# A change to a kernel

A Trainium2 kernel in Tile for eight cores. Each change is traced through the code before it is run; then its result is given, and at the end why.

## The inputs

From the reference program:

~~~python
kernel_name = 'mk_xattn_ffn_d1_seqx_r4_7cc1a6'
~~~

The reference program's inputs, by name, type and shape, before any split over the cores:

~~~text
x: bfloat16 [4, 1024, 256]
ctx_1024: bfloat16 [4, 77, 256]
L0_xattn_w_q: bfloat16 [256, 256]
L0_xattn_b_q: bfloat16 [256]
L0_xattn_w_kv: bfloat16 [512, 256]
L0_xattn_b_kv: bfloat16 [512]
L0_xattn_w_out: bfloat16 [256, 256]
L0_xattn_b_out: bfloat16 [256]
L0_ffn_wg: bfloat16 [256, 8]
L0_ffn_fc1_w: bfloat16 [8, 1024, 256]
L0_ffn_fc1_b: bfloat16 [8, 1024]
L0_ffn_fc2_w: bfloat16 [8, 1024, 256]
L0_ffn_fc2_b: bfloat16 [8, 256]
L0_ffn_ln_gamma: bfloat16 [256]
L0_ffn_ln_beta: bfloat16 [256]
~~~

## The kernel

This version passes the check below. Parts that the changes do not touch are left out, as marked.

~~~python
import contextlib
import numpy as np
import ml_dtypes
import concourse.bass as bass
import concourse.tile as tile
from concourse import mybir
from concourse.libnrt import PhysicalAddress, get_dma_mask_from_physical, logical_to_physical_core_id
F32 = mybir.dt.float32
BF16 = mybir.dt.bfloat16
F16 = mybir.dt.float16
I32 = mybir.dt.int32
U32 = mybir.dt.uint32
AX = mybir.AxisListType
OP = mybir.AluOpType
ACTF = mybir.ActivationFunctionType
ET = mybir.EngineType
P = 128
D = 256
T = 4
NTOK = 512
NH = 16
HD = 16
NK = 77
E = 8
HF = 1024
HC = 8
CAP = 1280.0
NSLOT = 1024
EPS_LN = 1e-5
EPS_GATE = 1.1920929e-07
GROUP = [list(range(8))]
def input_shard_spec():
    return {
        "x": (("core_a", "core_b"), "hbm", None),
# ... lines 35 to 44 stand in the diff
def kernel(tc, ins, outs):
    with contextlib.ExitStack() as st:
        _kernel(tc, ins, outs, st)
def _kernel(tc, ins, outs, st):
    nc = tc.nc
    x, ctx = ins["x"], ins["ctx_1024"]
    out = outs[0]
    def nosync(a, b):
        tc.add_manual_dep(a.ins, b.ins.name, mybir.DependencyInfo(mybir.DependencyClass.NoSync, mybir.DependencyReason.DATA), reason="order")
# ... lines 54 to 77 stand in the diff
                           np.arange(8)[None, :] * P + ar[:, None]], axis=1)
    c_f32 = _const(nc, "c_f32", f32c, F32)
    pref = (np.arange(8)[None, :] < np.arange(8)[:, None]).astype(np.float32)
    c_pref = _const(nc, "c_pref", pref, F32)
    cp = st.enter_context(tc.sbuf_pool(name="cp", bufs=1))
    wp = st.enter_context(tc.sbuf_pool(name="wp", bufs=1))
    sp = st.enter_context(tc.sbuf_pool(name="sp", bufs=1))
# ... lines 85 to 99 stand in the diff
    nc.sync.dma_start(out=wkv_n[:], in_=ins["L0_xattn_w_kv"].rearrange("(c p) i -> p c i", p=P))
    wq_n = wp.tile([P, 2, D], BF16, name="wq_n")
# ... lines 102 to 109 stand in the diff
    nc.sync.dma_start(out=wo_n[:], in_=ins["L0_xattn_w_out"].rearrange("(c p) i -> p c i", p=P))
    zero = cp.tile([P, 512], BF16, name="zero")
# ... lines 112 to 133 stand in the diff
    iota = cp.tile([P, NSLOT], F16, name="iota")
    nc.sync.dma_start(out=iota[:], in_=c_io[:, :])
    b1_bf = cp.tile([P, E, HC], BF16, name="b1_bf")
    rows = cp.tile([8, D], BF16, name="rows")
    prow = cp.tile([1, 8], F32, name="prow")
    ga_bc = cp.tile([P, D], BF16, name="ga_bc")
    be_bc = cp.tile([P, D], BF16, name="be_bc")
    w2 = wp.tile([P, E, HC, D], BF16, name="w2")
# ... lines 142 to 166 stand in the diff
        for t in (2 * h, 2 * h + 1):
            nc.vector.bn_stats(st1[:, t, :], x_sb[:, t, :])
        for t in (2 * h, 2 * h + 1):
            nc.vector.bn_aggr(mv1[:, t, :], st1[:, t, :])
        if True:
            ts = slice(2 * h, 2 * h + 2)
            nc.scalar.activation(rs1[:, ts], mv1[:, ts, 1], ACTF.Ln, bias=eps[:])
            nc.scalar.activation(rs1[:, ts], rs1[:, ts], ACTF.Exp, scale=-0.5)
    def norm1(t):
        nc.vector.tensor_scalar(xh1[:, t, :], x_sb[:, t, :], mv1[:, t, 0:1], rs1[:, t:t + 1], OP.subtract, OP.mult)
    cTp = pt_("pp", [P, 2, P], BF16, name="cTp")
    for c in range(2):
        nc.tensor.transpose(cTp[:, c, 0:NK], ctx_sb[:, c * P:(c + 1) * P], ident[0:NK, 0:NK])
    norm1(0)
    nc.vector.tensor_copy(ctxT[:, :, 0, :], cTp[:, :, 0:NK])
    wkvp = pt_("po", [P, 2, 4, P], BF16, name="wkvp")
    for ci in range(2):
        for co in range(4):
            nc.tensor.transpose(wkvp[:, ci, co, :], wkv_n[:, co, ci * P:(ci + 1) * P], ident)
    wkvs = wkvp[:].rearrange("p i a o -> p i (a o)").rearrange("p i (h two d) -> p two i h d", two=2, d=HD)
    wkvd = wkvT[:].rearrange("p i (two h d) -> p two i h d", two=2, d=HD)
# ... lines 188 to 239 stand in the diff
        wt = pt_("po", [P, HC, P], BF16, name="w1p")
        for hc in range(HC):
            nc.tensor.transpose(wt[:, hc, :], w1_n[:, hc, c * P:(c + 1) * P], ident)
        cpy = nc.scalar.copy(w1t[:, c], wt[:])
        for d in w2_loads[3:]:
            sync(d, cpy)
    def w1_send():
        with tc.collective(replica_groups=GROUP, shared_outs=[w1_all[:]], sems=1) as cc:
            (recv,) = cc.sems
            inc = cc.remote_dma_broadcast_einops(
# ... lines 250 to 311 stand in the diff
        for c in range(2):
            nc.tensor.matmul(po_[0:1, 2, :], bob[:, c:c + 1], wgc[:, c, :], start=(c == 0), stop=(c == 1))
        nc.vector.tensor_copy(wog[:], po_[:, 0:2, :])
        nc.vector.tensor_copy(bog[0:1, :], po_[0:1, 2, :])
    def wo_T():
        wt = pt_("pp", [P, 2, 2, P], BF16, name="wop")
        for ci in range(2):
# ... lines 319 to 335 stand in the diff
    mv2 = sp.tile([P, T, 2], F32, name="mv2")
# ... lines 337 to 353 stand in the diff
        nc.vector.reciprocal(rec[:], po[:, :, HD])
        val[t] = sp.tile([P, NH, HD], BF16, name="val", bufs=3)
        nc.vector.tensor_tensor(val[t][:], po[:, :, 0:HD], rec[:, :, None].to_broadcast([P, NH, HD]), OP.mult)
    def val_T(t):
        pvt = pt_("po", [P, 2, P], BF16, name="pvt")
        vflat = val[t][:].rearrange("p h d -> p (h d)")
        for c in range(2):
            nc.tensor.transpose(pvt[:, c, :], vflat[:, c * P:(c + 1) * P], ident)
        vT[t] = sp.tile([P, 2, P], BF16, name="vT", bufs=3)
        nc.scalar.copy(vT[t][:], pvt[:])
    def proj(t):
        o = pt_("pa", [P, D + E], name="px")
        pl = o[:, D:]
        for c in range(2):
            nc.tensor.matmul(pl, vT[t][:, c, :], wog[:, c, :], start=(c == 0), stop=False)
        for c in range(2):
            nc.tensor.matmul(pl, xT[:, c, t, :], wgc[:, c, :], start=False, stop=False)
        nc.tensor.matmul(pl, ones, bog[:], start=False, stop=True)
        for c in range(2):
            nc.tensor.matmul(o[:, 0:D], vT[t][:, c, :], woT[:, c].rearrange("p co o -> p (co o)"), start=(c == 0), stop=False)
        nc.tensor.matmul(o[:, 0:D], ident, x_sb[:, t, :], start=False, stop=False)
        nc.tensor.matmul(o[:, 0:D], ones, pads[:, 1, :], start=False, stop=True)
        nc.scalar.copy(x1[:, t, :], o[:, 0:D])
        return pl
    def top2(t, pl):
        nc.vector.max(top[:, t, :], pl)
        nc.vector.max_index(idx[:, t, :], top[:, t, :], pl)
    def stats(t):
        nc.vector.bn_stats(st2[:, t, :], x1[:, t, :])
        nc.vector.bn_aggr(mv2[:, t, :], st2[:, t, :])
    def rstd2(hf):
        ts = slice(2 * hf, 2 * hf + 2)
        nc.scalar.activation(rs2[:, ts], mv2[:, ts, 1], ACTF.Ln, bias=eps[:])
        nc.scalar.activation(rs2[:, ts], rs2[:, ts], ACTF.Exp, scale=-0.5)
    x1b = sp.tile([P, T, D], F32, name="x1b")
    inc = sp.tile([P, 1 + E * T], BF16, name="inc")
    xgT = sp.tile([P, 2, NSLOT + 512], BF16, name="xgT")
    ye = [sp.tile([P, 2, 512], BF16, name="ye%d" % i) for i in range(2)]
    b1c = cp.tile([P, E, HC], F32, name="b1c")
    one1 = cp.tile([1, P], F32, name="one1")
    g = nc.gpsimd
    g.memset(vfirst[:], 0.0)
    g.tensor_copy(vst[:, :, :, HD], vmask)
    g.tensor_copy(vfirst[:, 0:3, HD], vmask[:, 0, :])
    g.memset(bog[:], 0.0)
    g.memset(inc[:, 0:1], 0.0)
    g.memset(one1[:], 1.0)
    g.dma_start(out=rows[:], in_=ins["L0_ffn_fc2_b"][:, :])
    g.dma_start(out=b1_bf[:], in_=ins["L0_ffn_fc1_b"].rearrange("e (p c) -> p e c", c=HC))
    g.dma_start(out=be_bc[:], in_=ins["L0_ffn_ln_beta"][None, :].to_broadcast([P, D]))
    g.dma_start(out=ga_bc[:], in_=ins["L0_ffn_ln_gamma"][None, :].to_broadcast([P, D]))
# ... lines 405 to 445 stand in the diff
    top2(2, p2)
    p3 = proj(3)
    stats(1)
    top2(3, p3)
    rows_T()
    rstd2(0)
    for t in range(2):
        g.tensor_scalar(xh[:, t, :], x1[:, t, :], mv2[:, t, 0:1], rs2[:, t:t + 1], OP.subtract, OP.mult)
    for b in (xgT[:, :, NSLOT:], ye[0][:], ye[1][:]):
        g.memset(b, 0.0)
    g.tensor_copy(b1c[:], b1_bf[:])
    warm(2)
    front.close()
    ps = st.enter_context(tc.psum_pool(name="ps", bufs=4))
    def b1(shape, dt=F32, name="b1t"):
        return ps.tile(shape, dt, tag="b1", name=name, bufs=4)
    def b2(shape, dt=F32, name="b2t"):
        return ps.tile(shape, dt, tag="b2", name=name, bufs=2)
    mk = sp.tile([P, 2, E, T], BF16, name="mk")
    nc.vector.tensor_tensor(mk[:], idx[:, :, 0:2].rearrange("p t k -> p k t")[:, :, None, :].to_broadcast([P, 2, E, T]),
                            iota_e[:, None, :, None].to_broadcast([P, 2, E, T]), OP.is_equal)
    anyf = sp.tile([P, E, T], F32, name="anyf")
    nc.vector.tensor_tensor(anyf[:], mk[:, 0], mk[:, 1], OP.add)
    nc.vector.tensor_tensor_scan(inc[:, 1:], ones32, anyf[:].rearrange("p e t -> p (e t)"), 0.0, OP.mult, OP.add)
    pc = b1([P, 17], name="pc")
    X = inc[:, 0:33:4]
    nc.tensor.matmul(pc[:, 0:8], lom, X[:, 0:8], start=True, stop=False)
    nc.tensor.matmul(pc[:, 0:8], upm, X[:, 1:9], start=False, stop=True)
    nc.tensor.matmul(pc[:, 8:17], ones, X, start=True, stop=True)
    incl = sp.tile([P, 2, E, T], BF16, name="incl")
    nc.vector.tensor_tensor_scan(incl[:].rearrange("p k e t -> p (k e t)"), scanp, mk[:].rearrange("p k e t -> p (k e t)"),
                                 0.0, OP.mult, OP.add)
    pcc = b1([P, 32], name="pcc")
    nc.tensor.matmul(pcc[:, 0:16], upm, incl[:, :, :, T - 1], start=True, stop=True)
    nc.tensor.matmul(pcc[:, 16:32], ones, incl[:, :, :, T - 1], start=True, stop=True)
    wz = b1([P, 512], name="warm")
    for _ in range(6):
        nc.tensor.matmul(wz[:], zero[:, 0:P], zero[:], start=True, stop=True)
    stats(2)
    pos = sp.tile([P, E, T], F32, name="pos")
    nc.vector.tensor_tensor(pos[:], pc[:, 0:8, None].to_broadcast([P, E, T]), inc[:, 1:].rearrange("p (e t) -> p e t", t=T), OP.add)
    slm = sp.tile([P, 2, E, T], F32, name="slm")
    nc.vector.tensor_tensor(slm[:], mk[:], pos[:, None, :, :].to_broadcast([P, 2, E, T]), OP.mult)
    slot = sp.tile([P, 2, T], F32, name="slot")
    nc.vector.tensor_reduce(slot[:], slm[:].rearrange("p k e t -> p k t e"), AX.X, OP.add)
    nsum = sp.tile([P, T], F32, name="nsum")
    half2 = sp.tile([P, T], F32, name="half2")
    nc.vector.scalar_tensor_tensor(nsum[:], slot[:, 0], -1.0, slot[:, 1], OP.mult, OP.subtract)
    nc.vector.tensor_tensor(half2[:], slot[:, 0], slot[:, 1], OP.max)
    nc.vector.scalar_tensor_tensor(half2[:], half2[:], 2.0, nsum[:], OP.mult, OP.add)
    S = sp.tile([P, T, NSLOT], BF16, name="S")
    engs = {nc.tensor: ET.PE, nc.scalar: ET.Activation, nc.vector: ET.DVE}
    meti = sp.tile([P, 16], I32, name="meti")
    offs_f = sp.tile([P, 9], F32, name="offs_f")
    nf = sp.tile([P, 8], F32, name="nf")
    nb2 = sp.tile([P, T], F32, name="nb2")
    moves = {}
    def load_widths(eng):
        _, n = nc.values_load_multi_w_load_instructions(
            meti[0:1, 8:16], engines=[engs[eng]], min_val=1, max_val=NTOK,
            skip_runtime_bounds_check_because="each of 512 tokens picks an expert at most once")
        for e in range(E):
            moves[eng, e] = eng.move_shape([eng.shape_register(e)], [[(1, n[e])]])
    dd = {}
    def dist(t):
        dd[t] = sp.tile([P, NSLOT], F16, name="dd", bufs=2)
        if t % 2 == 0:
            nc.scalar.activation(dd[t][:], iota[:], ACTF.Abs, bias=nsum[:, t:t + 1], scale=2.0)
        else:
            nc.vector.tensor_scalar(dd[t][:], iota[:], 2.0, nsum[:, t:t + 1], OP.mult, OP.add)
            du = dd[t][:].bitcast(mybir.dt.uint16)
            nc.vector.tensor_scalar(du, du, 0x7FFF, None, OP.bitwise_and)
    def pick(t):
        nc.vector.tensor_scalar(S[:, t, :], dd[t][:], half2[:, t:t + 1], None, OP.is_equal)
    pg = [b2([P, 2, 512], name="pg") for c in range(2)]
    def gather(t, first, last):
        for half in range(2):
            for c in range(2):
                nc.tensor.matmul(pg[c][:, half, :], xh[:, t, c * P:(c + 1) * P], S[:, t, half * 512:(half + 1) * 512],
                                 start=first, stop=last)
    dist(0)
    dist(1)
    pick(1)
    stats(3)
    rstd2(1)
    nc.vector.scalar_tensor_tensor(nb2[:, 2:4], mv2[:, 2:4, 0], -1.0, rs2[:, 2:4], OP.mult, OP.mult)
    for t in range(2, 4):
        nc.scalar.activation(xh[:, t, :], x1[:, t, :], ACTF.Identity, bias=nb2[:, t:t + 1], scale=rs2[:, t:t + 1])
# ... lines 534 to 545 stand in the diff
    gather(2, False, True)
    load_widths(nc.tensor)
    mine = sp.tile([1, 16], F32, name="mine")
    every = sp.tile([1, 8, 16], F32, name="every")
    cum = sp.tile([P, 16], F32, name="cum")
    def counts():
        nc.vector.tensor_copy(cum[:], pcc[:, 0:16])
        nc.vector.tensor_copy(mine[:], pcc[0:1, 16:32])
        with tc.collective(replica_groups=GROUP, shared_outs=[every[:]], sems=1) as cc:
            (recv,) = cc.sems
# ... lines 556 to 567 stand in the diff
        sc2 = sp.tile([P, T, 2], F32, name="sc2")
        nc.vector.tensor_tensor(sc2[:], ex[:, :, 0:2], esum[:].to_broadcast([P, T, 2]), OP.mult)
        gs = sp.tile([P, T], F32, name="gs")
        nc.vector.tensor_reduce(gs[:], sc2[:], AX.X, OP.add)
        nc.vector.tensor_scalar(gs[:], gs[:], EPS_GATE, None, OP.max)
        nc.vector.reciprocal(gs[:], gs[:])
# ... lines 574 to 588 stand in the diff
        nc.scalar.copy(xgT[:, 1, hs], pg[1][:, half])
    gslot = sp.tile([P, 8], F32, name="gslot")
    adj = sp.tile([1, 3, 16], F32, name="adj")
    gd = sp.tile([P, E, T], BF16, name="gd")
    se = sp.tile([P, 8, 8], F32, name="se")
    gx = {}
    def gates_a():
        evw = sp.tile([1, 8, 16], F32, name="evw")
        ev = nc.vector.tensor_tensor(evw[:], every[:], prow[:, :, None].to_broadcast([1, 8, 16]), OP.mult)
        nosync(ev, staged[1])
        nc.vector.tensor_reduce(adj[:, 0, :], evw[:].rearrange("p r f -> p f r"), AX.X, OP.add)
        nc.vector.tensor_reduce(adj[:, 1, :], every[:].rearrange("p r f -> p f r"), AX.X, OP.add)
        nc.vector.tensor_copy(adj[:, 2, 0:8], adj[:, 0, 0:8])
        nc.vector.tensor_tensor(adj[:, 2, 8:16], adj[:, 0, 8:16], adj[:, 1, 0:8], OP.add)
        ge = sp.tile([P, 8, 9], F32, name="ge")
        nc.vector.tensor_tensor(ge[:], slotidx[:, :, None].to_broadcast([P, 8, 9]), offs_f[:, None, :].to_broadcast([P, 8, 9]), OP.is_ge)
        nc.vector.tensor_tensor(se[:], ge[:, :, 0:8], ge[:, :, 1:9], OP.subtract)
    def gates_b():
        gx["p"] = b1([P, 16], name="pad_")
        nc.tensor.matmul(gx["p"][:], one1[:], adj[:, 2, :], start=True, stop=True)
    def gates_c():
        thr = sp.tile([P, 16], F32, name="thr")
        nc.vector.scalar_tensor_tensor(thr[:], gx["p"][:], -1.0, cum[:], OP.add, OP.add)
        gl = sp.tile([P, 16, T], F32, name="gl")
        mkf = mk[:].rearrange("p k e t -> p (k e) t")
        nc.vector.tensor_tensor(gl[:], incl[:].rearrange("p k e t -> p (k e) t"), thr[:, :, None].to_broadcast([P, 16, T]), OP.add)
        nc.vector.tensor_tensor(gl[:], gl[:], mkf, OP.mult)
        loc = sp.tile([P, 2, T], F32, name="loc")
        nc.vector.tensor_reduce(loc[:], gl[:].rearrange("p (k e) t -> p k t e", k=2), AX.X, OP.add)
        nc.vector.scalar_tensor_tensor(gate[:], loc[:], CAP, gate[:], OP.is_lt, OP.mult)
        gd2 = sp.tile([P, 2, E, T], F32, name="gd2")
        nc.vector.tensor_tensor(gd2[:], mk[:], gate[:, :, None, :].to_broadcast([P, 2, E, T]), OP.mult)
        nc.vector.tensor_tensor(gd[:], gd2[:, 0], gd2[:, 1], OP.add)
    def gates_d():
        pgs = b1([P, 8, E], name="pgs")
        for j in range(8):
            for t in range(T):
                nc.tensor.matmul(pgs[:, j, :], S[:, t, j * P:(j + 1) * P], gd[:, :, t], start=(t == 0), stop=(t == T - 1))
        nc.vector.tensor_tensor(se[:], pgs[:], se[:], OP.mult)
        nc.vector.tensor_reduce(gslot[:], se[:], AX.X, OP.add)
    ST = sp.tile([P, HC, NTOK], BF16, name="ST")
    def sgt(j):
        pst = b1([P, T, P], BF16, name="pst")
        for t in range(T):
            nc.tensor.transpose(pst[:, t, :], S[:, t, j * P:(j + 1) * P], ident)
        nc.vector.tensor_copy(ST[:, j, :], pst[:].rearrange("p t q -> p (t q)"))
    yT = sp.tile([P, 2, NSLOT + 512], BF16, name="yT")
    xge = [sp.tile([P, 2, 512], BF16, name="xge%d" % i) for i in range(2)]
    hT = [sp.tile([P, HC, 512], BF16, name="hT%d" % i) for i in range(2)]
    allo = sp.tile([P, T, 8, D], BF16, name="allo", tag="big")
    last_silu = []
    def shaped(eng, ap, e):
        return ap.shape_from_register(eng.shape_register(e))
    staged = {}
    def stage(e):
        staged[e] = nc.vector.tensor_copy(xge[e % 2][:], xgT[:, :, bass.ds(offs[e], 512)])
    def fc1_pair(e, k):
        src = xgT if e == 0 else xge[e % 2]
        ph = b2([P, 2, 512], name="ph")
        for i in range(2):
            for c in range(2):
                m = nc.tensor.matmul(shaped(nc.tensor, ph[:, i, :], e), w1_all[:, e, c, 2 * k + i, :], shaped(nc.tensor, src[:, c, 0:512], e),
                                     start=(c == 0), stop=(c == 1))
                nosync(m, moves[nc.tensor, e])
        for i in range(2):
            hc = 2 * k + i
            a = nc.scalar.activation(shaped(nc.scalar, hT[e % 2][:, hc, :], e), shaped(nc.scalar, ph[:, i, :], e), ACTF.Silu,
                                     bias=b1c[:, e, hc:hc + 1])
            nosync(a, moves[nc.scalar, e])
            nosync(a, silu_set)
            last_silu[:] = [a]
    def fc2_pair(e, k, py):
        for c2 in range(2):
            for hc in (2 * k, 2 * k + 1):
                m = nc.tensor.matmul(shaped(nc.tensor, py[c2][:], e), w2[:, e, hc, c2 * P:(c2 + 1) * P],
                                     shaped(nc.tensor, hT[e % 2][:, hc, :], e), start=(hc == 0), stop=(hc == HC - 1))
# ... lines 665 to 671 stand in the diff
            else:
                v = nc.vector.tensor_scalar(shaped(nc.vector, ye[e % 2][:, c2, :], e), shaped(nc.vector, py[c2][:], e), bias, None, OP.add)
                nosync(v, moves[nc.vector, e])
        if e == E - 1:
            for c2 in range(2):
                nc.vector.tensor_copy(yT[:, c2, bass.ds(offs[e], 512)], ye[e % 2][:, c2, :])
        else:
            nc.vector.tensor_copy(yT[:, :, bass.ds(offs[e], 512)], ye[e % 2][:])
    def new_py():
        return [b1([P, 512], name="py") for _ in range(2)]
    extra = {0: [gates_a, lambda: sgt(0)], 1: [gates_b, lambda: sgt(1), lambda: sgt(2)], 2: [gates_c, lambda: sgt(3)], 3: [gates_d, lambda: sgt(4)],
             4: [lambda: sgt(5), lambda: sgt(6)], 5: [lambda: sgt(7)], 6: []}
    stage(1)
    for k in range(4):
        fc1_pair(0, k)
    for e in range(E - 1):
        if e + 2 < E:
            stage(e + 2)
        py = new_py()
        last = e + 1 == E - 1
        py7 = new_py() if last else None
        for k in range(4):
            fc1_pair(e + 1, k)
            fc2_pair(e, k, py)
            if last and k > 0:
                fc2_pair(e + 1, k - 1, py7)
        evac(e, py)
        for f in extra[e]:
            f()
    fc2_pair(E - 1, 3, py7)
    evac(E - 1, py7)
    tl = nc.scalar.preload_act_table_set("natural_log_exp_and_others")
    nosync(tl, last_silu[0])
    y = wp.tile([P, HC, D], BF16, name="y", tag="w1y")
    for q in range(4):
        pyt = b1([P, 2, D], BF16, name="pyt")
        for j in range(2):
            for c in range(2):
                nc.tensor.transpose(pyt[:, j, c * P:(c + 1) * P], yT[:, c, (q * 2 + j) * P:(q * 2 + j + 1) * P], ident)
        for j in range(2):
            jj = q * 2 + j
            if jj % 2 == 0 or jj == 7:
                nc.vector.tensor_scalar(y[:, jj, :], pyt[:, j, :], gslot[:, jj:jj + 1], None, OP.mult)
# ... lines 715 to 719 left out
    fin = sp.tile([P, T, D], BF16, name="fin")
    ov = out.rearrange("b s d -> (b s) d").rearrange("(r p t) d -> p r t d", r=8, t=T)
    pcb, tms = {}, {}
    def comb(t):
        pcb[t] = b1([P, D], name="pcb")
        for j in range(HC):
            nc.tensor.matmul(pcb[t][:], ST[:, j, t * P:(t + 1) * P], y[:, j, :], start=(j == 0), stop=False)
        nc.tensor.matmul(pcb[t][:], ident, xh[:, t, :], start=False, stop=True)
        nc.vector.bn_stats(st3[:, t, :], pcb[t][:])
        nc.vector.bn_aggr(mv3[:, t, :], st3[:, t, :])
        tl2 = nc.scalar.activation(rs3[:, t:t + 1], mv3[:, t, 1:2], ACTF.Ln, bias=eps[:])
        nosync(tl2, tl)
        nc.scalar.activation(rs3[:, t:t + 1], rs3[:, t:t + 1], ACTF.Exp, scale=-0.5)
        tms[t] = sp.tile([P, D], F32, name="tm", bufs=2)
        nc.vector.scalar_tensor_tensor(tms[t][:], pcb[t][:], mv3[:, t, 0:1], ga_bc[:], OP.subtract, OP.mult)
    for t in range(T):
        comb(t)
        nc.vector.scalar_tensor_tensor(fin[:, t, :], tms[t][:], rs3[:, t:t + 1], x1b[:, t, :], OP.mult, OP.add)
    with tc.collective(replica_groups=GROUP, shared_outs=[allo[:]], sems=T) as cc:
        for arm in tc.SwitchCoreId([ET.Pool, ET.SP], n=512):
            me = arm.logical % 8
            ph_ = [logical_to_physical_core_id(arm.logical - me + r, arm.node_id_4, trn_type="TRN2") for r in range(8)]
            pa = PhysicalAddress.from_phys(ph_[0], node_id=arm.node_id_4)
            masks = [get_dma_mask_from_physical(p_, ph_[0]) for p_ in ph_]
            for t in range(T):
                cc.remote_dma(allo[:, t, me, :], fin[:, t, :], remote_sem=cc.sems[t], pid=pa.pnc, routing_id=pa.rid,
                              dma_engine_mask=masks[me])
            if me == 0:
                for t in range(T):
                    cc.wait_inc(cc.sems[t], sum(bin(m).count("1") for m in masks), acquire=[allo[:, t]])
                for t in range(T):
                    nc.sync.dma_start(out=ov[:, :, t], in_=allo[:, t])
~~~

## The check

Each version is built for the chip and then run in the instruction-level simulator with its race detector on. The run must end, and the outputs must be finite and agree with the reference within bounds. A version can fail by a data race, a semaphore race, a deadlock, NaN or inf, wrong values, a read of memory that it has not written, or a refusal by the build. The simulator fills memory that was never written with NaN and refuses most reads of bytes that still belong to an earlier tile. Tile gives a tile its slot at its first write; tiles of one tag take their slots in the order in which the code first writes them, while other ready work may be reordered; a deadlock over slots is found when the kernel is built.

## Change 1, to the kernel above

~~~diff
--- before.py
+++ after.py
@@ -35,10 +35,12 @@
         "ctx_1024": (("core_a", "core_b"), None, None),
         "L0_ffn_fc1_w": (("core_a", "core_b", "hbm"), None, None),
     }
-RW = NK * 8
-NJ = 5
-H0 = [0, 1, 3, 4, 5]
-JR = [128, 128, 128, 128, RW - 4 * 128]
+NG = 3
+GH = [6, 6, 4]
+GW = 512
+CH = [(g, j, min(P, GH[g] * NK - j * P), 6 * g + ([0, 1, 3, 4] if g < 2 else [0, 1, 1])[j])
+      for g in range(NG) for j in range(4 if g < 2 else 3)]
+NC = len(CH)
 def _const(nc, name, arr, dt):
     np_dt = {BF16: ml_dtypes.bfloat16, F32: np.float32, F16: np.float16}[dt]
     return nc.inline_tensor(np.ascontiguousarray(arr).astype(np_dt), name=name)
@@ -54,24 +56,22 @@
     def sync(a, b):
         tc.add_manual_dep(a.ins, b.ins.name, mybir.DependencyInfo(mybir.DependencyClass.Sync, mybir.DependencyReason.DATA), reason="order")
     ar = np.arange(P)
-    blk = (ar[:, None] // HD == np.arange(8)[None, :]).astype(np.float32)
+    blk = (ar[:, None] // HD == np.arange(6)[None, :]).astype(np.float32)
     up = (ar[:, None] < ar[None, :]).astype(np.float32)
     lo = (ar[:, None] > ar[None, :]).astype(np.float32)
-    vm = np.zeros((P, NJ, 3), np.float32)
-    for j in range(NJ):
-        for r in range(P):
-            h = (j * P + r) // NK
-            if h < 8 and H0[j] <= h < H0[j] + 3:
-                vm[r, j, h - H0[j]] = 1.0
-    vm2 = np.concatenate([vm, vm], axis=1).reshape(P, -1)
+    vm = np.zeros((P, NC, 3), np.float32)
+    for n, (gi, j, r, h0) in enumerate(CH):
+        for q in range(r):
+            vm[q, n, 6 * gi + (j * P + q) // NK - h0] = 1.0
+    vm2 = vm.reshape(P, -1)
     bfc = np.concatenate([np.eye(P), blk, up, lo, np.ones((P, P)), vm2], axis=1)
     c_bf = _const(nc, "c_bf", bfc, BF16)
     NBF = bfc.shape[1]
-    selst = np.zeros((16, 2, RW), np.float32)
-    for c in range(2):
-        for r in range(RW):
-            selst[c * 8 + r // NK, c, r] = -1.0
-    c_sel = _const(nc, "c_sel", selst.reshape(16, -1), BF16)
+    selst = np.zeros((32, NG, GW), np.float32)
+    for gi in range(NG):
+        for q in range(GH[gi] * NK):
+            selst[q // NK, gi, q] = -1.0
+    c_sel = _const(nc, "c_sel", selst, BF16)
     c_io = _const(nc, "c_io", np.broadcast_to(np.arange(1, NSLOT + 1)[None, :], (P, NSLOT)), F16)
     scanpat = np.tile(np.array([0, 1, 1, 1.0]), 16)
     f32c = np.concatenate([np.broadcast_to(np.concatenate([np.arange(8), np.ones(32), scanpat])[None, :], (P, 104)),
@@ -85,15 +85,15 @@
     front = contextlib.ExitStack()
     psa = front.enter_context(tc.psum_pool(name="psa", bufs=2))
     def pt_(tag, shape, dt=F32, name="t"):
-        return psa.tile(shape, dt, tag=tag, name=name, bufs={"pa": 3, "pp": 2, "po": 2, "m": 1}[tag])
+        return psa.tile(shape, dt, tag=tag, name=name, bufs={"pa": 3, "pp": 3, "po": 2}[tag])
     st.enter_context(tc.manual_schedule(engines={ET.PE, ET.Activation, ET.DVE, ET.Pool}))
     x_sb = sp.tile([P, T, D], BF16, name="x_sb")
     xv = x[0].rearrange("(p t) d -> p t d", t=T)
-    idt = cp.tile([P, P + 8], BF16, name="idt")
-    ident, blkm = idt[:, 0:P], idt[:, P:P + 8]
+    idt = cp.tile([P, P + 6], BF16, name="idt")
+    ident, blkm = idt[:, 0:P], idt[:, P:P + 6]
     nc.sync.dma_start(out=x_sb[:, 0:2], in_=xv[:, 0:2])
     nc.scalar.dma_start(out=x_sb[:, 2:4], in_=xv[:, 2:4])
-    nc.scalar.dma_start(out=idt[:], in_=c_bf[:, 0:P + 8])
+    nc.scalar.dma_start(out=idt[:], in_=c_bf[:, 0:P + 6])
     ctx_sb = sp.tile([NK, D], BF16, name="ctx_sb")
     nc.scalar.dma_start(out=ctx_sb[:], in_=ctx[0])
     wkv_n = wp.tile([P, 4, D], BF16, name="wkv_n")
@@ -102,8 +102,8 @@
     nc.sync.dma_start(out=wq_n[:], in_=ins["L0_xattn_w_q"].rearrange("(c p) i -> p c i", p=P))
     w1_n = wp.tile([P, HC, D], BF16, name="w1_n", tag="w1y")
     nc.sync.dma_start(out=w1_n[:], in_=ins["L0_ffn_fc1_w"][0].rearrange("(p c) d -> p c d", c=HC))
-    kc = cp.tile([P, NBF - P - 8], BF16, name="kc")
-    nc.sync.dma_start(out=kc[:], in_=c_bf[:, P + 8:])
+    kc = cp.tile([P, NBF - P - 6], BF16, name="kc")
+    nc.sync.dma_start(out=kc[:], in_=c_bf[:, P + 6:])
     upm, lom, ones = (kc[:, i * P:(i + 1) * P] for i in range(3))
     vmask = kc[:, 3 * P:].rearrange("p (j h) -> p j h", h=3)
     wo_n = wp.tile([P, 2, D], BF16, name="wo_n")
@@ -112,22 +112,27 @@
     nc.vector.memset(zero[:], 0.0)
     eps = cp.tile([P, 1], F32, name="eps")
     nc.vector.memset(eps[:], EPS_LN)
-    brow = cp.tile([6, P], BF16, name="brow")
+    brow = cp.tile([3, D], BF16, name="brow")
     bkv = ins["L0_xattn_b_kv"].rearrange("(h two d) -> two h d", two=2, d=HD)
-    nc.gpsimd.dma_start(out=brow[0:2, :], in_=ins["L0_xattn_b_q"].rearrange("(c p) -> c p", p=P))
-    nc.gpsimd.dma_start(out=brow[2:4, :], in_=bkv[0].rearrange("(c h) d -> c h d", c=2))
-    nc.gpsimd.dma_start(out=brow[4:6, :], in_=ins["L0_xattn_b_out"].rearrange("(c p) -> c p", p=P))
-    sel = cp.tile([P, 2, RW], BF16, name="sel")
-    nc.vector.memset(sel[:], 0.0)
+    nc.gpsimd.dma_start(out=brow[0:1, :], in_=ins["L0_xattn_b_q"][None, :])
+    nc.gpsimd.dma_start(out=brow[1:2, :].rearrange("p (h d) -> p h d", d=HD), in_=bkv[0][None])
+    nc.gpsimd.dma_start(out=brow[2:3, :], in_=ins["L0_xattn_b_out"][None, :])
     pads = cp.tile([P, 2, D], BF16, name="pads")
     nc.vector.memset(pads[:], 0.0)
-    mpad = sp.tile([P, T, P], BF16, name="mpad")
-    nc.vector.memset(mpad[:], 0.0)
+    kbd = sp.tile([P, NG, GW], BF16, name="kbd")
+    nc.vector.memset(kbd[:], 0.0)
+    mpads = [sp.tile([P, NG, P], BF16, name="mpad%d" % i) for i in range(2)]
+    for i in range(2):
+        nc.vector.memset(mpads[i][:], 0.0)
+    qT = sp.tile([P, NG, NTOK], BF16, name="qT")
+    nc.vector.memset(qT[96:128], 0.0)
+    nc.vector.memset(qT[64:96, 2], 0.0)
+    wqT = wp.tile([P, 2, 256], BF16, name="wqT")
     wg_sb = cp.tile([P, 2, E], BF16, name="wg_sb")
     nc.gpsimd.dma_start(out=wg_sb[:], in_=ins["L0_ffn_wg"].rearrange("(c p) e -> p c e", p=P))
     nc.gpsimd.dma_start(out=pads[0:1, 0, :].rearrange("p (h d) -> p h d", d=HD), in_=bkv[1][None])
     nc.gpsimd.dma_start(out=pads[0:1, 1, :], in_=ins["L0_xattn_b_out"][None, :])
-    nc.sync.dma_start(out=sel[0:16].rearrange("p c r -> p (c r)"), in_=c_sel[:, :])
+    nc.sync.dma_start(out=kbd[96:128], in_=c_sel[:, :, :])
     fcol = cp.tile([P, f32c.shape[1]], F32, name="fcol")
     nc.sync.dma_start(out=fcol[:], in_=c_f32[:, :])
     iota_e, ones32, scanp, slotidx = fcol[:, 0:8], fcol[:, 8:40], fcol[:, 40:104], fcol[:, 104:112]
@@ -142,25 +147,21 @@
     w2_loads = [nc.sync.dma_start(out=w2[:, e], in_=ins["L0_ffn_fc2_w"][e].rearrange("(p c) d -> p c d", c=HC)) for e in range(E)]
     act_set = nc.scalar.preload_act_table_set("natural_log_exp_and_others")
     def warm(n):
-        z = pt_("m", [P, 512], name="warm")
+        z = pt_("pa", [P, 512], name="warm")
         for _ in range(n):
             nc.tensor.matmul(z[:], zero[:, 0:P], zero[:], start=True, stop=True)
-    def dummy(n):
-        z = pt_("m", [P, 256], name="warm")
-        for _ in range(n):
-            nc.tensor.matmul(z[:], zero[:, 0:P], zero[:, 0:256], start=True, stop=True)
     st1 = sp.tile([P, T, 6], F32, name="st1")
     mv1 = sp.tile([P, T, 2], F32, name="mv1")
     rs1 = sp.tile([P, T], F32, name="rs1")
     nb1 = sp.tile([P, T], F32, name="nb1")
     xh1 = sp.tile([P, T, D], BF16, name="xh1")
     xh1T = sp.tile([P, 2, T, P], BF16, name="xh1T")
-    wqT = wp.tile([P, 2, 2, P], BF16, name="wqT")
     wkvT = wp.tile([P, 2, 2 * D], BF16, name="wkvT")
     woT = wp.tile([P, 2, 2, P], BF16, name="woT")
     ctxT = sp.tile([P, 2, 9, NK], BF16, name="ctxT")
     xT = sp.tile([P, 2, T, P], BF16, name="xT")
-    bcol = cp.tile([P, 22], F32, name="bcol")
+    bcol = cp.tile([P, 16], F32, name="bcol")
+    bqk = cp.tile([P, NG, 3], F32, name="bqk")
     bob = cp.tile([P, 2], BF16, name="bob")
     warm(8)
     for h in range(2):
@@ -188,52 +189,64 @@
     nc.scalar.copy(wkvd[:, 0], wkvs[:, 0])
     for t in range(1, T):
         norm1(t)
-    nc.vector.tensor_copy(wkvd[:, 1], wkvs[:, 1])
-    wqp = pt_("po", [P, 2, 2, P], BF16, name="wqp")
+    wqp = pt_("pp", [P, 2, 2, P], BF16, name="wqp")
     for ci in range(2):
         for co in range(2):
             nc.tensor.transpose(wqp[:, ci, co, :], wq_n[:, co, ci * P:(ci + 1) * P], ident)
-    nc.scalar.copy(wqT[:], wqp[:])
-    pb = pt_("m", [P, 6], BF16, name="pb")
-    nc.tensor.transpose(pb[:, 0:6], brow[:, :], ident[0:6, 0:6])
-    nc.vector.tensor_copy(bcol[:, 0:6], pb[:])
-    nc.vector.tensor_copy(bob[:], pb[:, 4:6])
-    pks = []
+    nc.scalar.copy(wqT[:], wqp[:].rearrange("p i a o -> p i (a o)"))
+    pb = pt_("po", [P, 20], BF16, name="pb")
+    for gi in range(NG):
+        w = 16 * GH[gi]
+        nc.tensor.transpose(pb[0:w, 4 * gi:4 * gi + 3], brow[:, 96 * gi:96 * gi + w], ident[0:3, 0:3])
     for c in range(2):
-        pk = pt_("pp", [P, NK], name="pk")
-        for ci in range(2):
-            nc.tensor.matmul(pk[:], wkvT[:, ci, c * P:(c + 1) * P], ctxT[:, ci, 0, :], start=(ci == 0), stop=(ci == 1))
-        pks.append(pk)
+        nc.tensor.transpose(pb[:, 12 + 4 * c:15 + 4 * c], brow[:, c * P:(c + 1) * P], ident[0:3, 0:3])
+    xq = pt_("pa", [P, 2, T, P], BF16, name="xTp2")
+    for c in range(2):
+        for t in range(T):
+            nc.tensor.transpose(xq[:, c, t, :], x_sb[:, t, c * P:(c + 1) * P], ident)
+    xp = pt_("pa", [P, 2, T, P], BF16, name="xTp")
+    for c in range(2):
+        for t in range(T):
+            nc.tensor.transpose(xp[:, c, t, :], xh1[:, t, c * P:(c + 1) * P], ident)
+    nc.scalar.copy(xT[:, 0], xq[:, 0])
+    nc.vector.tensor_copy(bqk[0:96, 0:2], pb[0:96, 0:8].rearrange("p (g k) -> p g k", k=4)[:, :, 0:3])
+    nc.vector.tensor_copy(bqk[0:64, 2], pb[0:64, 8:11])
+    nc.vector.tensor_copy(bob[:], pb[:, 14:19:4])
+    nc.vector.tensor_copy(xh1T[:, 0], xp[:, 0])
+    nc.scalar.copy(xh1T[:, 1], xp[:, 1])
     for c in range(2):
         nc.gpsimd.tensor_copy(ctxT[:, c, 1:9, :], ctxT[:, c, 0:1, :].to_broadcast([P, 8, NK]))
-    kbd = sp.tile([P, 2, 8, NK], BF16, name="kbd")
-    kbdf = kbd[:].rearrange("p c h k -> p c (h k)")
-    kTs = []
-    for c in range(2):
-        kT = sp.tile([P, NK], BF16, name="kT%d" % c)
-        nc.vector.tensor_scalar(kT[:], pks[c][:], bcol[:, 2 + c:3 + c], None, OP.add)
-        kTs.append(kT)
-    def kb(eng, c):
-        eng.tensor_tensor(kbd[:, c], kTs[c][:, None, :].to_broadcast([P, 8, NK]), blkm[:, :, None].to_broadcast([P, 8, NK]), OP.mult)
-    kb(nc.gpsimd, 0)
-    dummy(2)
-    xp = pt_("po", [P, 2, T, P], BF16, name="xTp")
-    for c in (1, 0):
-        for t in range(T):
-            nc.tensor.transpose(xp[:, c, t, :], xh1[:, t, c * P:(c + 1) * P], ident)
-    nc.scalar.copy(xh1T[:, 1], xp[:, 1])
-    nc.vector.tensor_copy(xh1T[:, 0], xp[:, 0])
-    kb(nc.vector, 1)
-    dummy(3)
-    qT = sp.tile([P, 2, NTOK], BF16, name="qT")
-    for co in range(2):
+    pk = pt_("pp", [P, NG, NK], name="pk")
+    for gi in range(NG):
+        for ci in range(2):
+            nc.tensor.matmul(pk[0:16 * GH[gi], gi], wkvT[:, ci, 96 * gi:96 * gi + 16 * GH[gi]], ctxT[:, ci, 0, :], start=(ci == 0), stop=(ci == 1))
+    kT = sp.tile([P, NG, NK], BF16, name="kT")
+    def kbias(gi):
+        w = 16 * GH[gi]
+        nc.vector.tensor_scalar(kT[0:w, gi], pk[0:w, gi], bqk[0:w, gi, 1:2], None, OP.add)
+    def kb(eng, gi):
+        w, n = 16 * GH[gi], GH[gi]
+        eng.tensor_tensor(kbd[0:w, gi, 0:n * NK].rearrange("p (h k) -> p h k", k=NK), kT[0:w, gi, None, :].to_broadcast([w, n, NK]),
+                          blkm[0:w, 0:n, None].to_broadcast([w, n, NK]), OP.mult)
+    kbias(1)
+    kbias(2)
+    kbias(0)
+    kb(nc.gpsimd, 1)
+    kb(nc.gpsimd, 2)
+    kb(nc.vector, 0)
+    def q_mm(gi):
         pq = pt_("pp", [P, NTOK], name="pq")
         for ci in range(2):
-            nc.tensor.matmul(pq[:], wqT[:, ci, co, :], xh1T[:, ci].rearrange("p t q -> p (t q)"), start=(ci == 0), stop=(ci == 1))
-        if co == 0:
-            nc.scalar.activation(qT[:, co, :], pq[:], ACTF.Identity, bias=bcol[:, co:co + 1])
+            nc.tensor.matmul(pq[0:16 * GH[gi]], wqT[:, ci, 96 * gi:96 * gi + 16 * GH[gi]], xh1T[:, ci].rearrange("p t q -> p (t q)"), start=(ci == 0), stop=(ci == 1))
+        w = 16 * GH[gi]
+        if gi != 1:
+            nc.scalar.activation(qT[0:w, gi, :], pq[0:w], ACTF.Identity, bias=bqk[0:w, gi, 0:1])
         else:
-            nc.vector.tensor_scalar(qT[:, co, :], pq[:], bcol[:, co:co + 1], None, OP.add)
+            nc.vector.tensor_scalar(qT[0:w, gi, :], pq[0:w], bqk[0:w, gi, 0:1], None, OP.add)
+    for gi in range(NG):
+        q_mm(gi)
+    nc.vector.tensor_copy(wkvd[:, 1], wkvs[:, 1])
+    nc.scalar.copy(xT[:, 1], xq[:, 1])
     w1_all = wp.tile([P, E, 2, HC, P], BF16, name="w1_all")
     w1t = wp.tile([P, 2, HC, P], BF16, name="w1t")
     def w1_T(c):
@@ -250,62 +263,53 @@
                 w1_all[:].rearrange("p e c h q -> p e (c h q)"), w1t[:].rearrange("p c h q -> p (c h q)"),
                 remote_sem=recv, repeat="R p f -> S p R f")
             cc.wait_inc(recv, inc, acquire=[w1_all[:]])
-    mT = sp.tile([P, NTOK], BF16, name="mT")
-    units = [[(0, 0, 6)], [(0, 6, 8), (1, 0, 4)], [(1, 4, 8)]]
     def rowmax(t):
         tok = slice(t * P, (t + 1) * P)
-        h0 = 0
-        for u in units:
+        for gi in range(NG):
+            n = GH[gi]
             pa = pt_("pa", [P, 6, NK], name="pa")
-            n = 0
-            for c, a, b in u:
-                nc.tensor.matmul(pa[:, n:n + b - a, :], qT[:, c, tok], kbd[:, c, a:b, :], start=True, stop=True)
-                n += b - a
-            nc.vector.tensor_reduce(mpad[:, t, h0:h0 + n], pa[:, 0:n, :], AX.X, OP.max)
-            h0 += n
+            nc.tensor.matmul(pa[:, 0:n, :], qT[:, gi, tok], kbd[:, gi, 0:n * NK], start=True, stop=True)
+            nc.vector.tensor_reduce(mpads[t % 2][:, gi, 96:96 + n], pa[:, 0:n, :], AX.X, OP.max)
     def max_T(t):
-        pm = pt_("m", [P, P], BF16, name="pm")
-        nc.tensor.transpose(pm[:], mpad[:, t, :], ident)
-        nc.scalar.copy(mT[:, t * P:(t + 1) * P], pm[:])
-    pT = sp.tile([P, 2 * NJ, NTOK], BF16, name="pT", tag="big")
+        pm = pt_("po", [P, NG, P], BF16, name="pm")
+        for gi in range(NG):
+            nc.tensor.transpose(pm[:, gi, :], mpads[t % 2][:, gi, :], ident)
+        nc.scalar.copy(qT[96:128, :, t * P:(t + 1) * P], pm[96:128])
+    pT = sp.tile([P, NC, NTOK], BF16, name="pT", tag="big")
     def softexp(t):
         tok = slice(t * P, (t + 1) * P)
-        for grp in ([(0, j) for j in range(4)], [(1, j) for j in range(4)], [(0, 4), (1, 4)]):
+        for gi in range(NG):
+            m = 4 if gi < 2 else 3
             pp = pt_("pp", [P, 4, P], name="pp")
-            r = JR[grp[0][1]]
-            for k, (c, j) in enumerate(grp):
-                nc.tensor.matmul(pp[0:r, k, :], kbdf[:, c, j * P:j * P + r], qT[:, c, tok], start=True, stop=False)
-                nc.tensor.matmul(pp[0:r, k, :], sel[:, c, j * P:j * P + r], mT[:, tok], start=False, stop=True)
-            c, j = grp[0]
-            dst = pT[0:r, c * NJ:c * NJ + 4, tok] if j == 0 else pT[0:r, 4:2 * NJ:NJ, tok]
-            nc.scalar.activation(dst, pp[0:r, 0:len(grp)], ACTF.Exp, scale=0.25)
-    vst = sp.tile([P, 2 * NJ, 3, HD + 1], BF16, name="vst")
+            for j in range(m):
+                nc.tensor.matmul(pp[:, j, :], kbd[:, gi, j * P:(j + 1) * P], qT[:, gi, tok], start=True, stop=True)
+            nc.scalar.activation(pT[:, 4 * gi:4 * gi + m, tok], pp[:, 0:m], ACTF.Exp, scale=0.25)
+    vst = sp.tile([P, NC, 3, HD + 1], BF16, name="vst")
     vfirst = sp.tile([P, NH, HD + 1], BF16, name="vfirst")
     ctx9 = ctxT[:].rearrange("p c r k -> p c (r k)")
-    def vstack():
-        pv = pt_("m", [P, 2 * NJ, 3, HD], name="pv")
-        for c in range(2):
-            for j in range(NJ):
-                h = (c * 8 + H0[j]) * HD
-                for ci in range(2):
-                    nc.tensor.matmul(pv[:, c * NJ + j], ctx9[:, ci, j * P:(j + 1) * P], wkvT[:, ci, D + h:D + h + 3 * HD], start=(ci == 0), stop=False)
-                nc.tensor.matmul(pv[:, c * NJ + j], ones, pads[:, 0, h:h + 3 * HD], start=False, stop=True)
-        return pv
-    def vmaskit(pv):
-        nc.vector.tensor_tensor(vst[:, :, :, 0:HD], pv[:], vmask[:, :, :, None].to_broadcast([P, 2 * NJ, 3, HD]), OP.mult)
-        nc.vector.tensor_copy(vfirst[:, 0:3, 0:HD], vst[:, 0, :, 0:HD])
+    def vstack(lo_, hi_):
+        pv = pt_("po", [P, 8, 3, HD], name="pv")
+        for n in range(lo_, hi_):
+            gi, j, r, h0 = CH[n]
+            h = h0 * HD
+            for ci in range(2):
+                nc.tensor.matmul(pv[:, n - lo_], ctx9[:, ci, j * P:(j + 1) * P], wkvT[:, ci, D + h:D + h + 3 * HD], start=(ci == 0), stop=False)
+            nc.tensor.matmul(pv[:, n - lo_], ones, pads[:, 0, h:h + 3 * HD], start=False, stop=True)
+        nc.vector.tensor_tensor(vst[:, lo_:hi_, :, 0:HD], pv[:, 0:hi_ - lo_], vmask[:, lo_:hi_, :, None].to_broadcast([P, hi_ - lo_, 3, HD]), OP.mult)
+        if lo_ == 0:
+            nc.vector.tensor_copy(vfirst[:, 0:3, 0:HD], vst[:, 0, :, 0:HD])
     wgc = cp.tile([P, 2, E], BF16, name="wgc")
     wog = cp.tile([P, 2, E], BF16, name="wog")
     bog = cp.tile([P, E], BF16, name="bog")
     def router_prep():
-        pw = pt_("m", [P, E], name="pw")
+        pw = pt_("po", [P, E], name="pw")
         for c in range(2):
             nc.tensor.matmul(pw[:], ones, wg_sb[:, c, :], start=(c == 0), stop=(c == 1))
         mw = sp.tile([P, E], F32, name="mw")
         nc.vector.tensor_scalar(mw[:], pw[:], 1.0 / D, None, OP.mult)
         nc.vector.tensor_tensor(wgc[:], wg_sb[:], mw[:, None, :].to_broadcast([P, 2, E]), OP.subtract)
     def router_prep2():
-        po_ = pt_("m", [P, 3, E], name="pwo")
+        po_ = pt_("po", [P, 3, E], name="pwo")
         for ci in range(2):
             for c in range(2):
                 nc.tensor.matmul(po_[:, ci, :], wo_n[:, c, ci * P:(ci + 1) * P], wgc[:, c, :], start=(c == 0), stop=(c == 1))
@@ -319,17 +323,11 @@
             for co in range(2):
                 nc.tensor.transpose(wt[:, ci, co, :], wo_n[:, co, ci * P:(ci + 1) * P], ident)
         nc.scalar.copy(woT[:], wt[:])
-    def x_T():
-        xq = pt_("pp", [P, 2, T, P], BF16, name="xTp2")
-        for c in range(2):
-            for t in range(T):
-                nc.tensor.transpose(xq[:, c, t, :], x_sb[:, t, c * P:(c + 1) * P], ident)
-        nc.scalar.copy(xT[:], xq[:])
     def rows_T():
-        pr = pt_("m", [P, 16], BF16, name="pr")
+        pr = pt_("po", [P, 16], BF16, name="pr")
         for c in range(2):
             nc.tensor.transpose(pr[:, 8 * c:8 + 8 * c], rows[:, c * P:(c + 1) * P], ident[0:8, 0:8])
-        nc.vector.tensor_copy(bcol[:, 6:22], pr[:])
+        nc.vector.tensor_copy(bcol[:], pr[:])
     x1 = sp.tile([P, T, D], F32, name="x1")
     xh = sp.tile([P, T, D], BF16, name="xh")
     st2 = sp.tile([P, T, 6], F32, name="st2")
@@ -337,17 +335,15 @@
     rs2 = sp.tile([P, T], F32, name="rs2")
     top = sp.tile([P, T, 8], F32, name="top")
     idx = sp.tile([P, T, 8], U32, name="idx")
-    chunks = [(c, j) for c in range(2) for j in range(NJ)]
     val, vT = {}, {}
     def pv_mm(t):
         tok = slice(t * P, (t + 1) * P)
         po = pt_("po", [P, NH, HD + 1], name="po")
-        for n, (c, j) in enumerate(chunks):
-            r, h = JR[j], c * 8 + H0[j]
+        for n, (gi, j, r, h0) in enumerate(CH):
             if n == 0:
                 nc.tensor.matmul(po[:], pT[0:r, 0, tok], vfirst[0:r], start=True, stop=False)
             else:
-                nc.tensor.matmul(po[:, h:h + 3, :], pT[0:r, c * NJ + j, tok], vst[0:r, c * NJ + j], start=False, stop=(n == 2 * NJ - 1))
+                nc.tensor.matmul(po[:, h0:h0 + 3, :], pT[0:r, n, tok], vst[0:r, n], start=False, stop=(n == NC - 1))
         return po
     def normv(t, po):
         rec = sp.tile([P, NH], F32, name="rec", bufs=2)
@@ -405,41 +401,40 @@
     pid = g.partition_id()
     g.dma_start(out=prow[:], in_=c_pref[bass.ds(pid, 1), :])
     w1_T(0)
-    rowmax(0)
     w1_T(1)
     w1_send()
+    rowmax(0)
     rowmax(1)
     max_T(0)
     softexp(0)
+    wo_T()
     rowmax(2)
     max_T(1)
-    pv = vstack()
-    vmaskit(pv)
+    vstack(0, 6)
     softexp(1)
-    router_prep()
+    vstack(6, NC)
     rowmax(3)
     po0 = pv_mm(0)
     max_T(2)
     softexp(2)
+    router_prep()
     normv(0, po0)
-    wo_T()
-    x_T()
     router_prep2()
     po1 = pv_mm(1)
+    val_T(0)
     max_T(3)
     normv(1, po1)
-    val_T(0)
     softexp(3)
-    po2 = pv_mm(2)
-    normv(2, po2)
     p0 = proj(0)
     val_T(1)
+    po2 = pv_mm(2)
     top2(0, p0)
+    normv(2, po2)
     p1 = proj(1)
+    val_T(2)
     po3 = pv_mm(3)
-    val_T(2)
+    top2(1, p1)
     normv(3, po3)
-    top2(1, p1)
     p2 = proj(2)
     val_T(3)
     stats(0)
@@ -534,12 +529,22 @@
     pick(0)
     dist(3)
     dist(2)
-    pick(3)
     nc.vector.tensor_copy(offs_f[:], pc[:, 8:17])
     nc.vector.tensor_tensor(nf[:], offs_f[:, 1:9], offs_f[:, 0:8], OP.subtract)
     nc.vector.tensor_copy(meti[:, 0:8], offs_f[:, 0:8])
     nc.vector.tensor_scalar(meti[:, 8:16], nf[:], 1.0, None, OP.max)
+    ex = sp.tile([P, T, 8], F32, name="ex")
+    nc.vector.tensor_tensor(ex[:], top[:], top[:, :, 0:1].to_broadcast([P, T, 8]), OP.subtract)
+    nc.vector.tensor_tensor(ex[:], ex[:], rs2[:, :, None].to_broadcast([P, T, 8]), OP.mult)
+    nc.scalar.activation(ex[:], ex[:], ACTF.Exp)
+    silu_set = nc.scalar.preload_act_table_set("silu_and_others")
+    pick(3)
     pick(2)
+    _, offs = nc.values_load_multi_w_load_instructions(
+        meti[0:1, 0:8], engines=[ET.DVE], min_val=0, max_val=NSLOT,
+        skip_runtime_bounds_check_because="an exclusive count of 1024 picks")
+    load_widths(nc.vector)
+    load_widths(nc.scalar)
     gather(1, True, False)
     gather(0, False, False)
     gather(3, False, False)
@@ -556,12 +561,7 @@
             inc_ = cc.remote_dma_broadcast_einops(every[:], mine[:], remote_sem=recv, repeat="R p f -> S p R f")
             cc.wait_inc(recv, inc_, acquire=[every[:]])
     gate = sp.tile([P, 2, T], F32, name="gate")
-    ex = sp.tile([P, T, 8], F32, name="ex")
-    last_exp = []
     def gates_local():
-        nc.vector.tensor_tensor(ex[:], top[:], top[:, :, 0:1].to_broadcast([P, T, 8]), OP.subtract)
-        nc.vector.tensor_tensor(ex[:], ex[:], rs2[:, :, None].to_broadcast([P, T, 8]), OP.mult)
-        last_exp[:] = [nc.scalar.activation(ex[:], ex[:], ACTF.Exp)]
         esum = sp.tile([P, T, 1], F32, name="esum")
         nc.vector.tensor_reduce(esum[:], ex[:], AX.X, OP.add)
         nc.vector.reciprocal(esum[:], esum[:])
@@ -574,15 +574,8 @@
         nc.vector.tensor_tensor(gate[:], sc2[:].rearrange("p t k -> p k t"), gs[:, None, :].to_broadcast([P, 2, T]), OP.mult)
     counts()
     gates_local()
-    _, offs = nc.values_load_multi_w_load_instructions(
-        meti[0:1, 0:8], engines=[ET.DVE], min_val=0, max_val=NSLOT,
-        skip_runtime_bounds_check_because="an exclusive count of 1024 picks")
-    load_widths(nc.vector)
     for t in range(T):
         g.tensor_tensor(x1b[:, t, :], x1[:, t, :], be_bc[:], OP.add)
-    load_widths(nc.scalar)
-    silu_set = nc.scalar.preload_act_table_set("silu_and_others")
-    nosync(silu_set, last_exp[0])
     for half in range(2):
         hs = slice(half * 512, half * 512 + 512)
         nc.vector.tensor_copy(xgT[:, 0, hs], pg[0][:, half])
@@ -665,7 +658,7 @@
                 nosync(m, moves[nc.tensor, e])
     def evac(e, py):
         for c2 in range(2):
-            bias = bcol[:, 6 + 8 * c2 + e:7 + 8 * c2 + e]
+            bias = bcol[:, 8 * c2 + e:8 * c2 + e + 1]
             if e == E - 1 and c2 == 1:
                 v = nc.scalar.activation(shaped(nc.scalar, ye[e % 2][:, c2, :], e), shaped(nc.scalar, py[c2][:], e), ACTF.Identity, bias=bias)
                 nosync(v, moves[nc.scalar, e])
~~~

### Trace

1. The diff, in order.
- Constants: `RW`, `NJ`, `H0`, `JR` give way to `NG`, `GH`, `GW`, `CH`, `NC`; `blk`, `vm`, `selst` are rebuilt.
- PSUM tags: "m" goes, "pp" rises to 3; `idt`, `kc` shift by two columns.
- `brow` becomes [3, 256]; `kbd`, two `mpads`, `qT` get memsets; the selector lands in `kbd[96:128]`.
- `bqk` is new; `bcol` shrinks to 16 columns; `dummy`, `x_T` go.
- Q, K, row-max and exp run in three head groups; maxima go to `qT[96:128]`.
- `vstack` is split, small PSUM tiles move to "po", and the call order changes.
- `ex`, `silu_set`, `offs` and two `load_widths` move earlier; `last_exp` goes; the evac bias index changes.

2. `CH` by hand. Group 0 has 462 rows: r = 128, 128, 128, 78 and h0 = 0, 1, 3, 4. Row 128 is head 1, row 255 head 3, row 256 head 3, row 384 head 4, row 461 head 5, so `h - h0` stays in 0..2. Group 1 repeats this plus 6. Group 2 has 308 rows: r = 128, 128, 52, h0 = 12, 13, 13; row 307 is head 15, offset 2. `NC` is 11 and the largest head slice is 13:16. `vm2` is 33 columns, matching `vmask`'s h=3 split into 11.

3. Is the score right? `kbd` rows 0:w hold the block-diagonal K, rows 96..127 hold -1 in row 96 + q//77. `rowmax(t)` multiplies by `qT[:, gi, tok]`, whose rows 96:128 are still zero from `nc.vector.memset(qT[96:128], 0.0)`, because `max_T(t)` alone writes that token slice and follows `rowmax(t)`. `max_T` transposes `mpads`, columns 96..96+n, so head h arrives on partition 96+h, matching `selst[q // NK, gi, q]`. `softexp(t)` then gets score minus max in one matmul. The max was bf16 before too, through `mpad` and `mT`.

4. Who writes every byte the K=128 matmuls read? `qT`: rows 0:96 of groups 0 and 1 and 0:64 of group 2 by `q_mm`, `qT[64:96, 2]` and 96:128 by memset. `kbd`: whole memset, then DMA on 96:128 and `kb` on 0:w. Columns 462:512, and 308:384 of group 2, are zero below row 96 and zero in `selst`, so exp gives 1 there; `pv_mm` reads only `pT[0:r]`. `mpads` are memset whole. `bqk[64:96, 2]` is never read, since w is 64. No unwritten byte is read.

5. The bias transposes: `pb[0:w, 4 * gi:4 * gi + 3]` is an odd bf16 count. The Trainium skill's PSUM page says that an odd count zeroes the half-word after the last element and that a transpose overwrites. Element 3 of each four is that half-word, and no copy takes it: `[:, :, 0:3]`, `8:11`, and `14:19:4`, which picks 14 and 18, row 2 (b_out) of each 128. Starts 0, 4, 8, 12, 16 are word aligned. `bqk` index 0 is q, 1 is k, as used.

6. PSUM space: 3 + 3 + 2 = 8 banks. The largest tiles are `pq`, `pp` and `warm` at 2048 bytes, `xTp` and `wkvp` at 2048, `pv` at 1536, `pk` at 924. Each fits one bank. `pk`'s three accumulation groups share a bank but run one after another; each `start` clears bits, not finished data. `vstack` is sequential the same way.

7. Slots of "pp": cTp, wqp, pk, then pq for 0, 1, 2. pq 0 follows the `ctxT` copy, pq 1 the `wqT` copy, pq 2 the `kbias` reads, all earlier in the code. "pa": warm, xTp2, xTp; the `xT[:, 1]` and `xh1T` reads precede `rowmax(0)`.

8. Slots of "po", two of them. wkvp's last read, `wkvd[:, 1]`, precedes `w1_T(0)`; pb's reads precede `w1_T(1)`. Then comes po0, pm of `max_T(2)`, and pw of `router_prep`, while `normv(0, po0)` comes after `router_prep`. Does pw wait for po0? With strict rotation, pw would need po0's slot, and the DVE read of pw stands in front of `normv(0)`: a cycle. pm's slot, however, is free after its scalar copy inside `max_T(2)`. Slots come from a free pool, which the unchanged code needs as well: `pad_`, pst, pst, py, py with bufs=4 puts the second py four after `pad_`, which `gates_c` reads only after `evac(2)`. So pw takes pm's slot.

9. Later "po": pwo follows `normv(0)`; po1 and pvt 0 are live, pvt 0 is copied at once, pm of `max_T(3)` takes its slot, then `normv(1)`. pvt 1 precedes po2; `normv(2)` precedes pvt 2 and po3; pvt 3 follows `normv(3)`. At most two are live. `val` and `vT` keep three buffers with readers before reuse.

10. V path: `ctx9` columns reach 512 of 693 and `wkvT` slices reach D + 256. `vst` columns 0..5 and 6..10 are both written before `pv_mm(0)`, the ones column by the Pool copy. `vfirst` comes from the first half. `softexp` writes `pT[:, 4*gi:4*gi+m]`, indices 0-3, 4-7, 8-10, the order of `CH`.

11. Operand legality: partition starts are 0, 64 and 96, with 32 rows at 64 and 96. The Pool `kb` calls use SBUF only; all inputs start at partition 0. `kT[0:w, gi, None, :]` mixes an integer and None; indexing is NumPy-like. The bf16 max reduce has the same output dtype as before. `xp` is read by DVE and ACT in one bank, and Tile orders same-bank pairs.

12. Tail moves: `ex` needs `top` and all of `rs2`; `rstd2(1)` comes before. `Exp` precedes `silu_set` on ACT, and only copies and Identity besides Silu follow until `tl`. `meti` is written before the moved register loads; `offs` and `moves` exist before `stage` and `fc1_pair`. `bcol` index 8*c2+e matches `rows_T`'s halves.

13. Leftovers: no printed line still names `sel`, `mT`, `mpad`, `JR`, `dummy`, `x_T` or tag "m". SBUF does not grow materially: `sel`, `mT` and the second kT go, and `pT` at 11 KiB sits under `allo`'s 16 KiB.

14. Weighing: no fault was found. The riskiest place is pw while po0 is live, closed by pm's earlier release and free-pool allocation; next is the max row in `qT[96:128]`, closed by `max_T(t)` after `rowmax(t)`. The forecast is a pass.

Verdict before the run: it passes the check (chance of passing: 82 in 100).

### Result

The version passed the check.

## Why change 1 passed

A near version read memory that it had not written, or went out of bounds:

~~~text
concourse.bass_interp.WorkerFailure: Worker process crashed during simulation: 1 (exit code 1), 2 (exit code 1), 3 (exit code 1), 4 (exit code 1), 5 (exit code 1), 6 (exit code 1), 7 (exit code 1), 8 (exit code 1)
Worker 1 raised RuntimeError: Attempt to read data for sbuf tensor wkvT_176 (id: 37) accessed memory that's partially uninitialized
(The other workers' errors are in this exception's `raised`, and on stderr.)
~~~

From that version to this one:

~~~diff
--- before.py
+++ after.py
@@ -128,6 +128,5 @@
     nc.vector.memset(qT[96:128], 0.0)
     nc.vector.memset(qT[64:96, 2], 0.0)
-    wqT = wp.tile([P, 2, 320], BF16, name="wqT")
-    nc.vector.memset(wqT[:, :, 256:], 0.0)
+    wqT = wp.tile([P, 2, 256], BF16, name="wqT")
     wg_sb = cp.tile([P, 2, E], BF16, name="wg_sb")
     nc.gpsimd.dma_start(out=wg_sb[:], in_=ins["L0_ffn_wg"].rearrange("(c p) e -> p c e", p=P))
@@ -195,5 +194,5 @@
         for co in range(2):
             nc.tensor.transpose(wqp[:, ci, co, :], wq_n[:, co, ci * P:(ci + 1) * P], ident)
-    nc.scalar.copy(wqT[:, :, 0:256], wqp[:].rearrange("p i a o -> p i (a o)"))
+    nc.scalar.copy(wqT[:], wqp[:].rearrange("p i a o -> p i (a o)"))
     pb = pt_("po", [P, 20], BF16, name="pb")
     for gi in range(NG):
@@ -221,5 +220,5 @@
     for gi in range(NG):
         for ci in range(2):
-            nc.tensor.matmul(pk[:, gi], wkvT[:, ci, 96 * gi:96 * gi + P], ctxT[:, ci, 0, :], start=(ci == 0), stop=(ci == 1))
+            nc.tensor.matmul(pk[0:16 * GH[gi], gi], wkvT[:, ci, 96 * gi:96 * gi + 16 * GH[gi]], ctxT[:, ci, 0, :], start=(ci == 0), stop=(ci == 1))
     kT = sp.tile([P, NG, NK], BF16, name="kT")
     def kbias(gi):
@@ -239,5 +238,5 @@
         pq = pt_("pp", [P, NTOK], name="pq")
         for ci in range(2):
-            nc.tensor.matmul(pq[:], wqT[:, ci, 96 * gi:96 * gi + P], xh1T[:, ci].rearrange("p t q -> p (t q)"), start=(ci == 0), stop=(ci == 1))
+            nc.tensor.matmul(pq[0:16 * GH[gi]], wqT[:, ci, 96 * gi:96 * gi + 16 * GH[gi]], xh1T[:, ci].rearrange("p t q -> p (t q)"), start=(ci == 0), stop=(ci == 1))
         w = 16 * GH[gi]
         if gi != 1:
~~~

The tightest place is the K projection, issued while only half of `wkvT` exists. `wkvd[:, 0]`, the K half, is copied early by `nc.scalar.copy(wkvd[:, 0], wkvs[:, 0])`. This change moves `nc.vector.tensor_copy(wkvd[:, 1], wkvs[:, 1])`, the V half, to after the `q_mm` loop. The K half is columns 0:256 of `wkvT`.

The passing line reads `wkvT[:, ci, 96 * gi:96 * gi + 16 * GH[gi]]`: 0:96, 96:192 and 192:256, so it ends exactly at the K half.

The near version read `96 * gi:96 * gi + P`; for group 2 that is 192:320, of which 256:320 is V weights that no earlier instruction had written. Its message, a partially uninitialized read of `wkvT_176`, fits that read; the instruction itself is not named, but this is the only differing line that reads `wkvT`. The rule comes from the message and the check: no matmul may read operand bytes not yet written.

`wqT` had the same overrun, but there the near version padded it to 320 columns and zeroed `wqT[:, :, 256:]`; now its slice ends at 256 too. The outputs `pk[0:16 * GH[gi], gi]` and `pq[0:16 * GH[gi]]` shrink alike, and `kbias`, `kb` and the `qT` copies read only `0:w`.

On a chip. No chip run of this version is shown, and a pass in the simulator leaves that open.

The trace in hindsight. The forecast was right, but no step closed the place where the near version broke. Step 4 ended "No unwritten byte is read" without listing `wkvT`, whose V half is written after `pk`; the conclusion is true, yet the K slices 0:96, 96:192, 192:256 were not counted. Step 7 mentions `pk` only for its slot.

Step 10 took `wkvT` up to `D + 256` without placing the moved copy before `vstack(0, 6)`; it does stand earlier.

Step 8 rested on free-pool slot choice; the build's success settles that no slot cycle exists in this order. Step 11's `kT[0:w, gi, None, :]` was assumed legal, and the pass settles it for the build. Step 8's "Then comes po0" skips four "po" tiles after `w1_T(1)`: pm of `max_T(0)` and of `max_T(1)`, and two pv; each is read inside its own function, so the conclusion stands. Step 6's list of the largest tiles leaves out w1p at 2048 bytes and pa at 1848, which both fit one bank. No false number was found.

To carry over. When a change postpones the write of one half of a weight tile, compute the last column of every earlier matmul slice of it, especially the shorter final group, against the half already written.
